# A change to a kernel

A Trainium2 kernel in raw Bass. Each change is traced through the code before it is run; then its result is given, and at the end why.

## The inputs

The reference program's inputs, by name, type and shape:

~~~text
L0_attn_x: float32 [16, 256, 128]
L0_attn_gamma_in: float32 [128]
L0_attn_Wq: float32 [128, 1024]
L0_attn_Wk: float32 [128, 1024]
L0_attn_Wv: float32 [128, 1024]
L0_attn_gnn_w: float32 [2, 64, 64]
L0_attn_gnn_b: float32 [2, 64]
L0_attn_lin_w: float32 [64, 64]
L0_attn_lin_b: float32 [64]
L0_attn_Wo: float32 [1024, 128]
L0_attn_gamma_out: float32 [128]
L0_ffn_norm_weight: float32 [128]
L0_ffn_router_weight: float32 [8, 128]
L0_ffn_gate_up_weight: float32 [8, 704, 128]
L0_ffn_down_weight: float32 [8, 128, 352]
L0_ffn_residual_alpha: float32 []
~~~

## The kernel

This version passes the check below. Parts that the changes do not touch are left out, as marked.

~~~python
from contextlib import ExitStack
import concourse.bass as bass
from concourse import mybir
P = 128
BATCHES, TOKENS, DIM = 16, 256, 128
HEADS, DHEAD = 16, 64
PAIRS = HEADS // 2
TILES = TOKENS // P
HD = HEADS * DHEAD
ALL = BATCHES * TOKENS
EXPERTS, HID = 8, 352
SORTED = BATCHES - 2
KEPT = BATCHES - SORTED
BT = KEPT * TILES
BLOCK = BT * P
CHOICES = 2
SIDE = TILES * CHOICES
ROOM = SORTED * TILES
STEPS = SORTED * SIDE + EXPERTS
UNROLL = 4
GROUPS = STEPS // UNROLL
SLOT_ROWS = (EXPERTS * ROOM + EXPERTS) * P
CLEAR = 8
CHUNKS = [(c, min(P, HID - c)) for c in range(0, HID, P)]
NC = len(CHUNKS)
EPS_LN, EPS_RMS = 1e-5, 1e-6
MASKED = -3.0e38
SCALE = DHEAD ** -0.5
f32, f32r, bf16, u32 = mybir.dt.float32, mybir.dt.float32r, mybir.dt.bfloat16, mybir.dt.uint32
ALU = mybir.AluOpType
ACT = mybir.ActivationFunctionType
X = mybir.AxisListType.X
assert STEPS % UNROLL == 0 and SLOT_ROWS % (CLEAR * P) == 0
class Signal:
    def __init__(self, sem, per):
        self.sem, self.per = sem, per
    def wait(self, engine, turn, k):
        engine.wait_ge(self.sem, turn * self.per + k)
def build_program(nc, x, wq, wk, wv, wvT, gnn_w, gnn_b, lin_wT, lin_b, wo, gamma_in, gamma_out,
# ... lines 40 to 42 left out
    def sb(name, shape, dt=f32, where=ctx):
        return where.enter_context(nc.sbuf_tensor(name, shape, dt))
    def sem(name):
        return ctx.enter_context(nc.semaphore(name))
    with ctx:
        bank = [ctx.enter_context(nc.psum_tensor(f"bank{i}", [P, 512], f32)) for i in range(8)]
# ... lines 49 to 108 left out
        def at(name, shape, dt=f32):
            return sb(name, shape, dt, attn)
# ... lines 111 to 184 left out
        d_max = Signal(sem("d_max"), 2 * PAIRS)
        a_exp = Signal(sem("a_exp"), 2 * PAIRS)
        d_e = Signal(sem("d_e"), PAIRS)
        d_w = Signal(sem("d_w"), PAIRS)
# ... lines 189 to 191 left out
        s_d, a_d = Signal(sem("s_d"), PAIRS), Signal(sem("a_d"), PAIRS)
# ... lines 193 to 195 left out
        s_f1, d_z1 = Signal(sem("s_f1"), PAIRS), Signal(sem("d_z1"), PAIRS)
# ... lines 197 to 207 left out
        s_pre = Signal(sem("s_pre"), 1)
        d_pl = Signal(sem("d_pl"), 6)
        z_free = Signal(sem("z_free"), 16 * SIDE)
        w_clear, d_tab, k_row, k_eq = sem("w_clear"), sem("d_tab"), sem("k_row"), sem("k_eq")
# ... lines 212 to 223 left out
        def xt(t):
            return slice(t * P, (t + 1) * P)
        def tokens(b):
            return bass.ds(b * TILES, TILES)
        SMALL_ALL = 17 * 16
        POWERS = (3, 9, 13)
        NORMED = 14
        GAP, ONE_HOT = 3, 7
        TABLES = 11
        LOGITS, PLACES = slice(0, TILES * EXPERTS), slice(0, (SIDE + 1) * EXPERTS)
        KEPT_Z = STEPS - 4
        LATE = 2
        def step(g, i):
            return g * UNROLL + i
        def live(g, i):
            return not isinstance(g, int) or 0 <= step(g, i) < STEPS
        def turn(g, i):
            return g + i // UNROLL, i % UNROLL
        def at_step(g, i):
            return bass.ds(step(g, i), 1)
        block = ctx.enter_context(nc.Block())
        @block.sync
        def _(sp):
# ... lines 247 to 276 left out
            def rows_of(regs, g):
                if isinstance(g, int) and not 0 <= g < GROUPS:
                    return None
                sp.load(regs, step_row[0:1, bass.ds(g * UNROLL, UNROLL)])
                return [sp.snap(r, min_val=0, max_val=SLOT_ROWS - P) for r in regs]
            def load(g, i, row):
                if live(g, i - UNROLL):
                    s_tz.wait(sp, step(g, i - UNROLL), 1)
                sp.dma_start(zin[:, i, :], slots[bass.ds(row, P), :]).then_inc(w_zin[i].sem, 16)
            def store(g, i, row):
                d_zout.wait(sp, step(g, i), 1)
                sp.dma_start(slots[bass.ds(row, P), :], zout[:, i, :]).then_inc(w_zout[i].sem, 16)
            def sorted_group(g):
                into, back = rows_of(load_reg, g), rows_of(store_reg, g - LATE)
                for i in range(UNROLL):
                    if into is not None:
                        load(g, i, into[i])
                    if back is not None:
                        store(g - LATE, i, back[i])
# ... lines 296 to 312 left out
        def _(pool):
# ... lines 314 to 339 left out
            def deviation(b, step, d_step):
                d_ln.wait(pool, b, d_step)
                nc.gpsimd.tensor_tensor(rstd[:, :], ve[:, :], half[:, 0:TILES], ALU.pow).then_inc(p_ln.sem, 1)
            def graph(b, n):
                s = n % 3
                d_w.wait(pool, b, n + 1)
                nc.gpsimd.tensor_tensor(ea[:, s], ea[:, s],
                                        wgt[:, s, 0:2].unsqueeze(2).to_broadcast([P, 2, P]), ALU.mult)
                nc.gpsimd.tensor_tensor(eb[:, s], eb[:, s],
                                        wgt[:, s, 2:4].unsqueeze(2).to_broadcast([P, 2, 2 * P]),
                                        ALU.mult).then_inc(p_g.sem, 1)
                nc.gpsimd.tensor_tensor(deg[:, s], den[:, s, :].unsqueeze(2).to_broadcast([P, 4, DHEAD]),
                                        rs[:, s, :].unsqueeze(2).to_broadcast([P, 4, DHEAD]),
                                        ALU.mult).then_inc(p_deg.sem, 1)
            def token_power(p, i):
                d_st.wait(pool, p, POWERS[i])
                nc.gpsimd.tensor_tensor(rs4[:, :], ve4[:, :], half[:, :], ALU.pow).then_inc(p_st.sem, 1)
            def scatter(p, c):
                nc.gpsimd.indirect_dma_start(slots, bass.IndirectOffsetOnAxis(ap=row_now[:, c:c + 1], axis=0),
                                             z4[:, c % TILES, :], None).then_inc(z_free.sem, 16)
            def phase2(b, before, after):
                if before is not None:
                    token_power(before, 0)
                if after is not None:
                    deviation(after, 0, 3)
                if before is not None:
                    token_power(before, 1)
                if after is not None:
                    deviation(after, 1, 7)
                if before is not None:
                    token_power(before, 2)
            def phase1(b, before):
                for n in range(PAIRS):
                    if before is not None and n == PAIRS - 3:
                        d_pl.wait(pool, before, 6)
                    graph(b, n)
                    if before is not None and n == PAIRS - 3:
                        scatter(before, 0)
                    if before is not None and n >= PAIRS - 3:
                        scatter(before, n - (PAIRS - 4))
                if before is not None:
                    z_free.wait(pool, before, z_free.per)
# ... lines 382 to 407 left out
        def _(pe):
            def product(o, st, mo, first, last, **more):
                nc_mm = nc.tensor.matmul
                return nc_mm(o, st, mo, start=first, stop=last, **more)
            def product3(o, st_hi, st_lo, mo_hi, mo_lo, first=True, last=True, **more):
                product(o, st_hi, mo_lo, first, False, **more)
                product(o, st_lo, mo_hi, False, False, **more)
                return product(o, st_hi, mo_hi, False, last, **more)
            def prepare_weights():
                pe.wait_ge(k_pool, 3)
                pe.wait_ge(w_w, 5 * 16)
                pe.wait_ge(w_small, SMALL_ALL)
                for g in range(PAIRS):
                    mm = product(bank[2 + g // 4][:, (g % 4) * P:(g % 4 + 1) * P], linT[:, :], wo_sb[:, g, :], True, True)
                mm.then_inc(k_pe, 1)
                for g in range(PAIRS):
                    mm = product(bank[4][:, 0:P], wvt[:, g, :], wo_sb[:, g, :], g == 0, g == PAIRS - 1)
                for g in range(PAIRS):
                    mm = product(bank[5][:, 0:1], wo_sb[:, g, :], lb[:, :], g == 0, g == PAIRS - 1)
                mm.then_inc(k_pe, 1)
            def x_transposed(b):
                d_ln.wait(pe, b, 8)
                for t in range(TILES):
                    mm = nc.tensor.transpose(bank[6][:, xt(t)], xn[:, t, :], ident[:, :])
                mm.then_inc(s_xt.sem, 1)
            def values(b, c, earlier):
                t, h = c // 2, c % 2
                if earlier is not None:
                    (d_z1, a_g1, a_g1, d_z2)[c].wait(pe, earlier, (PAIRS, PAIRS - 1, PAIRS, PAIRS - 1)[c])
                cols = slice(h * 512, (h + 1) * 512)
                product3(bank[1 + c][:, :], xt_hi[:, xt(t)], xt_lo[:, xt(t)],
                         v_hi[:, cols], v_lo[:, cols]).then_inc(s_v.sem, 1)
            def queries_keys(b, n):
                if n == 0:
                    a_xt.wait(pe, b, 1)
                    d_xt.wait(pe, b, 1)
                else:
                    a_qk.wait(pe, b, n)
                cols = slice(n * P, (n + 1) * P)
                product3(bank[0][:, 0:TOKENS], w_hi[:, 0, cols], w_lo[:, 0, cols], xt_hi[:, :], xt_lo[:, :])
                product3(bank[0][:, TOKENS:], w_hi[:, 1, cols], w_lo[:, 1, cols],
                         xt_hi[:, :], xt_lo[:, :]).then_inc(s_qk.sem, 1)
            def scores(b, n):
# ... lines 451 to 453 left out
                else:
                    a_exp.wait(pe, b, 2 * n - 1)
                q, k = qT[:, n % 2], kT[:, n % 2]
                product(bank[1][:, 0:2 * P], ident_bf[:, :], mask[:, :, :], True, False)
                product(bank[1][:, 0:2 * P], q[:, xt(0)], k[:, :, xt(0)], False, True).then_inc(s_s.sem, 1)
                if n >= 1:
                    a_exp.wait(pe, b, 2 * n)
                sb1 = bank[2][:, :].rearrange("p (h j) -> p h j", h=2)
                product(sb1[:, :, xt(1)], ident_bf[:, :], mask[:, :, :], True, False, skip_group_check=True)
                product(bank[2][:, :], q[:, xt(1)], k[:, :, :], False, True,
                        skip_group_check=True).then_inc(s_s.sem, 1)
            def transposes(b, n):
                s = n % 3
                p_g.wait(pe, b, n + 1)
                if n >= 1:
                    a_gt.wait(pe, b, n)
                else:
                    a_v.wait(pe, b, 4)
                for a in range(2):
                    nc.tensor.transpose(bank[3][:, a * TOKENS:a * TOKENS + P], ea[:, s, a, :], ident[:, :])
                    nc.tensor.transpose(bank[3][:, a * TOKENS + P:(a + 1) * TOKENS], eb[:, s, a, 0:P], ident[:, :])
                for a in range(2):
                    mm = nc.tensor.transpose(bank[4][:, a * P:(a + 1) * P], eb[:, s, a, P:], ident[:, :])
                mm.then_inc(s_t.sem, 1)
            def mixed(o, left, n):
                for tile, moving, cols in ((0, gt0, slice(0, TOKENS)), (1, gt1, slice(P, TOKENS))):
                    for a in range(2):
                        rows = slice(a * DHEAD, (a + 1) * DHEAD)
                        mm = product(o[rows, cols], left(tile, a), moving[:, n, a, :], tile == 0,
                                     tile == 1, skip_group_check=True)
                return mm
            def differences(b, n):
                a_gt.wait(pe, b, n + 1)
                if n == 0:
                    a_v.wait(pe, b, 4)
                else:
                    a_d.wait(pe, b, n)
                mixed(bank[5][:, 0:TOKENS], lambda t, a: vnat[:, t, n * P + a * DHEAD:n * P + (a + 1) * DHEAD], n)
                for t in range(TILES):
                    mm = nc.tensor.transpose(bank[5][:, TOKENS + t * P:TOKENS + (t + 1) * P],
                                             vnat[:, t, n * P:(n + 1) * P], ident[:, :])
                mm.then_inc(s_d.sem, 1)
            def degrees(b, n):
                p_deg.wait(pe, b, n + 1)
                if n >= 1:
                    d_a.wait(pe, b, n)
                for t in range(TILES):
                    mm = nc.tensor.transpose(
                        bank[6][:, xt(t)],
                        deg[:, n % 3, 2 * t:2 * t + 2, :].rearrange("p a c -> p (a c)"), ident[:, :])
                mm.then_inc(s_deg.sem, 1)
            def output_natural(b):
                d_yT.wait(pe, b, 1)
                for t in range(TILES):
                    mm = nc.tensor.transpose(bank[7][:, xt(t)], yT[:, xt(t)], ident[:, :])
                mm.then_inc(s_yn.sem, 1)
            def layer1(b, n):
                a_d.wait(pe, b, n + 1)
                if n >= 2:
                    d_z1.wait(pe, b, n - 1)
                product(bank[n % 2][:, 0:TOKENS], gw[:, 0, :], gvT[:, n, :], True, True).then_inc(s_f1.sem, 1)
            def layer2_in(b, n):
                a_f1.wait(pe, b, n + 1)
                if n >= 2:
                    a_g1.wait(pe, b, n - 1)
                for t in range(TILES):
                    mm = product(bank[2 + n % 2][:, xt(t)], f1T[:, n % 4, xt(t)], gw[:, 1, :], True, True)
                mm.then_inc(s_g1.sem, 1)
            def layer2(b, n):
                a_g1.wait(pe, b, n + 1)
                if n >= 2:
                    d_z2.wait(pe, b, n - 1)
                mixed(bank[4 + n % 2][:, 0:TOKENS],
                      lambda t, a: g1[:, n % 2, t, a * DHEAD:(a + 1) * DHEAD], n).then_inc(s_h2.sem, 1)
            def output_start(b, before):
                if before is not None:
                    d_y.wait(pe, before, 1)
                product3(bank[7][:, 0:TOKENS], cy_hi[:, :], cy_lo[:, :], xt_hi[:, :], xt_lo[:, :], last=False)
            def output_graph(b, n):
                a_f2.wait(pe, b, n + 1)
                product(bank[7][:, 0:TOKENS], lwo[:, n, :], f2T[:, n % 2, :], False, False)
            def output_attended(b, pairs):
                if pairs[0] == 0:
                    d_a.wait(pe, b, PAIRS)
                for n in pairs:
                    mm = product(bank[7][:, 0:TOKENS], wo_sb[:, n, :], aT[:, n, :], False, n == PAIRS - 1)
                if n == PAIRS - 1:
                    mm.then_inc(s_y.sem, 1)
            HALVES = (range(0, PAIRS // 2), range(PAIRS // 2, PAIRS))
            def phase1(b, before, tokens_of=None):
                for n in range(PAIRS + 2):
                    if n == PAIRS + 1:
                        layer1(b, 1)
                        if tokens_of is not None:
                            d_pl.wait(pe, tokens_of, 3)
                        output_start(b, before)
                    if n >= 2:
                        transposes(b, n - 2)
                    if n + 1 < PAIRS:
                        queries_keys(b, n + 1)
                    if n < PAIRS:
                        scores(b, n)
                    if tokens_of is not None:
                        if n == 1:
                            logits(tokens_of, bank[6])
                        if n == 2:
                            d_ch.wait(pe, tokens_of, 1)
                        if n == 4:
                            d_y.wait(pe, before, 1)
                            places(tokens_of)
                    if n == 0 and before is not None:
                        output_graph(before, PAIRS - 1)
                    if n <= 1 and before is not None:
                        output_attended(before, HALVES[n])
                    if n == PAIRS:
                        layer1(b, 0)
                    if n == PAIRS + 1:
                        layer2_in(b, 0)
                    if n >= 2:
                        differences(b, n - 2)
                        degrees(b, n - 2)
                    if n == 2 and before is not None:
                        output_natural(before)
            def phase2(b, before, after):
                for n in range(2, PAIRS + 2):
                    if n < PAIRS:
                        layer1(b, n)
                    if n - 1 < PAIRS:
                        layer2_in(b, n - 1)
                    layer2(b, n - 2)
                    if n >= 3:
                        output_graph(b, n - 3)
                    if after is not None:
                        if n == 7:
                            d_a.wait(pe, b, PAIRS)
                            x_transposed(after)
                        if n == 8:
                            d_z1.wait(pe, b, PAIRS - 1)
                            queries_keys(after, 0)
                        if n == 9:
                            for c in range(4):
                                values(after, c, b)
                    if before is not None and n == 9:
                        if after is not None:
                            d_xt.wait(pe, after, 1)
                        else:
                            d_a.wait(pe, b, PAIRS)
                        tokens_transposed(before, bank[6])
            def tokens_transposed(p, o):
                d_st.wait(pe, p, NORMED)
                for t in range(TILES):
                    mm = nc.tensor.transpose(o[:, xt(t)], z4[:, t, :], ident[:, :])
                mm.then_inc(s_zt.sem, 1)
            def logits(p, o):
                a_zt.wait(pe, p, 1)
                for t in range(TILES):
                    mm = product(o[:, t * EXPERTS:(t + 1) * EXPERTS], zT[:, xt(t)], rtT[:, :], True, True)
                mm.then_inc(s_lg.sem, 1)
            def places(p):
                d_ch.wait(pe, p, ONE_HOT)
                o = bank[7][:, PLACES].rearrange("p (c e) -> p c e", e=EXPERTS)
                product(o, before_bf[:, :], eq_bf[:, :, :], True, False, skip_group_check=True)
                for c in range(SIDE):
                    mm = product(o[:, c + 1:, :], ones_bf[:, :],
                                 eq_bf[:, c:c + 1, :].to_broadcast([P, SIDE - c, EXPERTS]), False, c == SIDE - 1,
                                 skip_group_check=True)
                mm.then_inc(s_pre.sem, 1)
            expert_reg = [pe.alloc_register(f"expert{i}") for i in range(2 * UNROLL)]
            def load_experts(g):
                first = min(g, 1) if isinstance(g, int) else 1
                n = UNROLL * (1 + first)
                pe.load(expert_reg[:n], step_expert[0:1, bass.ds((g - first) * UNROLL, n)])
                e = [pe.snap(r, min_val=0, max_val=EXPERTS - 1) for r in expert_reg[:n]]
                return {i - first * UNROLL: v for i, v in enumerate(e)}
            def slots_transposed(g, i):
                if not live(g, i):
                    return
                q, s = turn(g, i)
                w_zin[s].wait(pe, q, 16)
                nc.tensor.transpose(bank[4][:, 0:P], zin[:, s, :], ident[:, :]).then_inc(s_tz.sem, 1)
            def sorted_gate_up(g, i, expert):
                if not live(g, i):
                    return
                j = step(g, i)
                e = expert[i]
                d_zlo.wait(pe, j, 1)
                if live(g, i - 2):
                    d_hid.wait(pe, step(g, i - 2), 1)
                def half_of(w, part):
                    return w[:, bass.ds(e, 1), part * HID:(part + 1) * HID].rearrange("p o h -> p (o h)")
                for part in range(2):
                    mm = product3(bank[2 * part + i % 2][:, 0:HID], sz_hi[:, i % 2, :], sz_lo[:, i % 2, :],
                                  half_of(gu_hi, part), half_of(gu_lo, part))
                    if part == 0:
                        mm.then_inc(s_gu.sem, 1)
                mm.then_inc(s_gu.sem, 1)
            def hidden_transposed(g, i):
                if not live(g, i):
                    return
                d_hid.wait(pe, step(g, i), 1)
                if live(g, i - 2):
                    a_ht.wait(pe, step(g, i - 2), 1)
                for c in range(NC):
                    mm = nc.tensor.transpose(bank[5 + i % 2][:, xt(c)], shid[:, i % 2, xt(c)], ident[:, :])
                mm.then_inc(s_ht.sem, 1)
            def sorted_down(g, i, expert):
                if not live(g, i):
                    return
                e = expert[i]
                a_ht.wait(pe, step(g, i), 1)
                if live(g, i - 1):
                    d_zout.wait(pe, step(g, i - 1), 1)
                for c in range(NC):
                    mm = product(bank[7][:, 0:DIM], shT[:, i % 2, c, :],
                                 dn[:, bass.ds(e, 1), c, :].rearrange("p o d -> p (o d)"), c == 0, c == NC - 1)
                mm.then_inc(s_down.sem, 1)
            def sorted_group(g):
                expert = load_experts(g)
                for i in range(UNROLL):
                    sorted_gate_up(g, i, expert)
                    if live(g, i + 1):
                        d_zlo.wait(pe, step(g, i + 1), 1)
                    kept_tokens(g, i)
                    slots_transposed(g, i + 2)
                    if isinstance(g, int) and g == 0 and i == 0:
                        output_natural(BATCHES - 1)
                        d_y.wait(pe, BATCHES - 1, 1)
# ... lines 681 to 683 left out
            def kept_tokens(g, i):
                if isinstance(g, int):
                    j = step(g, i)
                    if j == 1:
                        logits(BATCHES - 2, bank[4])
                        d_ch.wait(pe, BATCHES - 2, 1)
                    if j == KEPT_Z:
                        tokens_transposed(BATCHES - 1, bank[4])
                        a_zt.wait(pe, BATCHES - 1, 1)
                    if j == KEPT_Z + 1:
                        logits(BATCHES - 1, bank[4])
                        d_ch.wait(pe, BATCHES - 1, 1)
# ... lines 696 to 709 left out
            def gate_up(i):
                e, c = i // NC, i % NC
                at_, n = CHUNKS[c]
                for part, o, done in ((0, bank[i % 2], s_gt), (1, bank[2 + i % 2], s_up)):
                    cols = slice(part * HID + at_, part * HID + at_ + n)
                    if part == 0 and i >= 2:
                        pe.wait_ge(a_sg, i - 1)
                    if part == 1 and i >= 2:
                        pe.wait_ge(d_h, i - 1)
                    product3(o[0:n, :], gu_hi[:, e, cols], gu_lo[:, e, cols],
                             zt[:, 0, :], zt[:, 1, :]).then_inc(done, 1)
            def down(e):
                pe.wait_ge(d_h, (e + 1) * NC)
                if e >= 2:
                    pe.wait_ge(d_acc, e - 1)
                for t in range(BT):
                    for c, (_, n) in enumerate(CHUNKS):
                        mm = product(bank[4 + e % 2][:, xt(t)], hT[0:n, e % 2, c, xt(t)], dn[0:n, e, c, :],
                                     c == 0, c == NC - 1)
                mm.then_inc(s_dn, 1)
            def every_expert():
                pe.wait_ge(d_zt, 2 * KEPT)
                d_hid.wait(pe, STEPS, 0)
                for i in range(EXPERTS * NC):
                    gate_up(i)
                    if i == 0:
                        a_ht.wait(pe, STEPS, 0)
                        pe.wait_ge(d_comb, KEPT)
                    if i % NC == 0 and i > 0:
                        down(i // NC - 1)
                down(EXPERTS - 1)
# ... lines 741 to 755 left out
                output_attended(BATCHES - 1, half_)
            slots_transposed(0, 0)
            d_zlo.wait(pe, 0, 1)
            slots_transposed(0, 1)
            sorted_stage()
            every_expert()
        @block.scalar
        def _(act):
            def copy(o, i, **more):
                return nc.scalar.activation(o, i, ACT.Copy, **more)
            def prepare_weights():
                act.wait_ge(k_pe, 1)
                copy(lwo[:, 0:4, :], bank[2][:, :].rearrange("p (g n) -> p g n", g=4))
                copy(lwo[:, 4:8, :], bank[3][:, :].rearrange("p (g n) -> p g n", g=4))
                act.wait_ge(k_pe, 2)
                copy(yb[:, :], bank[5][:, 0:1]).then_inc(k_act, 1)
            def x_high(b, earlier):
                s_xt.wait(act, b, 1)
                if earlier is not None:
                    s_f1.wait(act, earlier, PAIRS)
                copy(xt_hi[:, :], bank[6][:, 0:TOKENS], scale=gin[:, :]).then_inc(a_xt.sem, 1)
            def values(b, c):
                s_v.wait(act, b, c + 1)
                t, h = c // 2, c % 2
                copy(vnat[:, t, h * 512:(h + 1) * 512], bank[1 + c][:, :]).then_inc(a_v.sem, 1)
            def queries_keys(b, n):
                s_qk.wait(act, b, n + 1)
                copy(qT[:, n % 2, :], bank[0][:, 0:TOKENS])
                for a in range(2):
                    rows = slice(a * DHEAD, (a + 1) * DHEAD)
                    done = copy(kT[rows, n % 2, a, :], bank[0][rows, TOKENS:], scale=SCALE)
                done.then_inc(a_qk.sem, 1)
            def exps(b, n, t):
                d_max.wait(act, b, 2 * n + 1 + t)
                s, width = n % 3, (t + 1) * P
                e = eb if t else ea
                for a in range(2):
                    i = 2 * t + a
                    done = nc.scalar.activation(e[:, s, a, :], bank[1 + t][:, a * width:(a + 1) * width], ACT.Exp,
                                                bias=nmax[:, s, i:i + 1], accum_out=ssum[:, s, i:i + 1])
                done.then_inc(a_exp.sem, 1)
            def graph(b, n):
                s_t.wait(act, b, n + 1)
                copy(gt0[:, n, :, :], bank[3][:, :].rearrange("p (a i) -> p a i", a=2))
                copy(gt1[:, n, :, :], bank[4][:, 0:2 * P].rearrange("p (a i) -> p a i", a=2)).then_inc(a_gt.sem, 1)
            def differences(b, n):
                s_d.wait(act, b, n + 1)
                copy(gvT[:, n, :], bank[5][:, 0:TOKENS])
                copy(vT[:, n, :], bank[5][:, TOKENS:]).then_inc(a_d.sem, 1)
            def gelu1(b, n):
                d_z1.wait(act, b, n + 1)
                nc.scalar.activation(f1T[:, n % 4, :], z1[:, n % 2, :], ACT.Gelu,
                                     bias=gb[:, 0:1]).then_inc(a_f1.sem, 1)
            def layer2_in(b, n):
                s_g1.wait(act, b, n + 1)
                copy(g1[:, n % 2, :, :],
                     bank[2 + n % 2][:, 0:TOKENS].rearrange("p (t d) -> p t d", t=TILES)).then_inc(a_g1.sem, 1)
            def gelu2(b, n):
                d_z2.wait(act, b, n + 1)
                nc.scalar.activation(f2T[:, n % 2, :], z2[:, n % 2, :], ACT.Gelu,
                                     bias=gb[:, 1:2]).then_inc(a_f2.sem, 1)
            def phase1(b, tokens_of=None):
                for n in range(PAIRS + 2):
                    if n >= 2:
                        graph(b, n - 2)
                    if n + 1 < PAIRS:
                        queries_keys(b, n + 1)
                    if n < PAIRS:
                        exps(b, n, 0)
                        exps(b, n, 1)
                    if n >= PAIRS:
                        gelu1(b, n - PAIRS)
                    if n >= 2:
                        differences(b, n - 2)
                    if tokens_of is not None and n == 2:
                        shares_ratio(tokens_of)
            def phase2(b, before, after):
                layer2_in(b, 0)
                for n in range(2, PAIRS + 2):
                    if n < PAIRS:
                        gelu1(b, n)
                    if n - 1 < PAIRS:
                        layer2_in(b, n - 1)
                    if n == 8 and after is not None:
                        x_high(after, b)
                    if after is not None and n == 9:
                        queries_keys(after, 0)
                    gelu2(b, n - 2)
                    if after is not None and n == 9:
                        for c in range(4):
                            values(after, c)
                    if before is not None and n == 9:
                        tokens_transposed(before, bank[6])
            def tokens_transposed(p, o):
                s_zt.wait(act, p, 1)
                copy(zT[:, :], o[:, 0:TOKENS], scale=normw[:, :]).then_inc(a_zt.sem, 1)
            def shares_ratio(p):
                d_ch.wait(act, p, GAP)
                nc.scalar.activation(ratio[:, :], gap[:, :], ACT.Exp, scale=-1.0).then_inc(a_ratio.sem, 1)
            def slots_high(g, i):
                if not live(g, i):
                    return
                s_tz.wait(act, step(g, i), 1)
                if live(g, i - 2):
                    s_gu.wait(act, 2 * step(g, i - 2), 2)
                copy(sz_hi[:, i % 2, :], bank[4][:, 0:P], scale=normw[:, :]).then_inc(a_zh.sem, 1)
            def silu(g, i):
                if not live(g, i):
                    return
                s_gu.wait(act, 2 * step(g, i), 1)
                if live(g, i - 2):
                    d_hid.wait(act, step(g, i - 2), 1)
                nc.scalar.activation(ssg[:, i % 2, :], bank[i % 2][:, 0:HID], ACT.Silu).then_inc(a_silu.sem, 1)
            def hidden_transposed(g, i):
                if not live(g, i):
                    return
                s_ht.wait(act, step(g, i), 1)
                if live(g, i - 2):
                    s_down.wait(act, step(g, i - 2), 1)
                copy(shT[:, i % 2, :, :],
                     bank[5 + i % 2][:, 0:NC * P].rearrange("p (c n) -> p c n", c=NC)).then_inc(a_ht.sem, 1)
            def sorted_group(g):
                for i in range(UNROLL):
                    silu(g, i)
                    if isinstance(g, int) and step(g, i) == KEPT_Z:
                        tokens_transposed(BATCHES - 1, bank[4])
                    slots_high(g, i + 2)
                    hidden_transposed(g, i - 1)
                    if isinstance(g, int) and step(g, i) == 4:
                        shares_ratio(BATCHES - 2)
            def sorted_stage():
                slots_high(0, 0)
                slots_high(0, 1)
                for g in range(2):
                    sorted_group(g)
                with act.Fori(2, GROUPS - 1) as g:
                    sorted_group(g)
                sorted_group(GROUPS - 1)
                hidden_transposed(GROUPS, -1)
            def every_expert():
                for i in range(EXPERTS * NC):
                    n = CHUNKS[i % NC][1]
                    act.wait_ge(s_gt, i + 1)
                    if i >= 2:
                        act.wait_ge(d_h, i - 1)
                    nc.scalar.activation(sg[0:n, i % 2, :], bank[i % 2][0:n, :], ACT.Silu).then_inc(a_sg, 1)
            act.wait_ge(w_small, SMALL_ALL)
            act.wait_ge(k_pool, 2)
            prepare_weights()
            x_high(0, None)
            queries_keys(0, 0)
            for c in range(4):
                values(0, c)
            phase1(0)
            phase2(0, None, 1)
            phase1(1)
            with act.Fori(1, BATCHES - 1) as b:
                phase2(b, b - 1, b + 1)
                phase1(b + 1, b - 1)
            phase2(BATCHES - 1, BATCHES - 2, None)
            sorted_stage()
            shares_ratio(BATCHES - 1)
            every_expert()
        @block.vector
        def _(dve):
            V = nc.vector
            def prepare_weights():
                dve.wait_ge(k_pool, 3)
                V.tensor_copy(ident_bf[:, :], ident[:, :])
                V.tensor_copy(before_bf[:, :], before_f[:, :])
                for a in range(2):
                    V.tensor_copy(mask[:, a, :], maskf[:, :])
                dve.wait_ge(w_w, 5 * 16)
                V.tensor_copy(v_hi[:, :], raw[:, 2, :])
# ... lines 930 to 937 left out
                dve.wait_ge(k_pe, 2)
                V.tensor_copy(cy_hi[:, :], bank[4][:, 0:P]).then_inc(k_dve, 1)
                dve.wait_ge(k_dve, 3)
                V.tensor_tensor(cy_lo[:, :], bank[4][:, 0:P], cy_hi[:, :].bitcast(f32),
                                ALU.subtract).then_inc(k_dve, 1)
                dve.wait_ge(k_act, 1)
                dve.wait_ge(w_small, SMALL_ALL)
                dve.wait_ge(k_dve, 4)
                V.tensor_scalar(alph[:, :], alph[:, :], -0.5, 2.0, ALU.max, ALU.min).then_inc(k_dve, 1)
            def wait_ahead(signal, turn, k):
                signal.wait(dve, turn, k)
                V.memset(hold[:, :], 0.0)
            def stats(b, src, step):
                for t in range(TILES):
                    done = V.bn_stats(stat[:, t, :], src(t))
                done.then_inc(d_ln.sem, 1)
            def aggregate(b, step):
                wait_ahead(d_ln, b, step)
                for t in range(TILES):
                    done = V.bn_aggr(mv_[:, t, :], stat[:, t, :])
                done.then_inc(d_ln.sem, 1)
                d_ln.wait(dve, b, step + 1)
                V.tensor_scalar(ve[:, :], mv_[:, :, 1], EPS_LN, None, ALU.add).then_inc(d_ln.sem, 1)
            def normalise(b, step, power, o, src):
                p_ln.wait(dve, b, power)
                for t in range(TILES):
                    done = V.tensor_scalar(o[:, t, :], src(t), mv_[:, t, 0:1], rstd[:, t:t + 1],
                                           ALU.subtract, ALU.mult)
                done.then_inc(d_ln.sem, 1)
            def x_tile(b):
                return lambda t: x_all[:, bass.ds(b * TILES + t, 1), :].rearrange("p o d -> p (o d)")
            def norm_step(b, i):
                if i == 0:
                    stats(b, x_tile(b), 0)
                if i == 1:
                    aggregate(b, 1)
                if i == 2:
                    normalise(b, 3, 1, xh, x_tile(b))
                if i == 3:
                    wait_ahead(d_ln, b, 4)
                    stats(b, lambda t: xh[:, t, :], 4)
                if i == 4:
                    aggregate(b, 5)
                if i == 5:
                    normalise(b, 7, 2, xn, lambda t: xh[:, t, :])
            def x_low(b):
                a_xt.wait(dve, b, 1)
                V.scalar_tensor_tensor(xt_lo[:, :], bank[6][:, 0:TOKENS], gin[:, :],
                                       xt_hi[:, :].bitcast(f32), ALU.mult, ALU.subtract).then_inc(d_xt.sem, 1)
            def maxima(b, n, t):
                s_s.wait(dve, b, 2 * n + 1 + t)
                width = (t + 1) * P
                V.tensor_reduce(nmax[:, n % 3, 2 * t:2 * t + 2],
                                bank[1 + t][:, 0:2 * width].rearrange("p (a j) -> p a j", a=2), X, ALU.max,
                                negate=True).then_inc(d_max.sem, 1)
            def adjacency(b, n):
                s = n % 3
                a_exp.wait(dve, b, 2 * n + 2)
                V.reciprocal(rs[:, s, :], ssum[:, s, :])
                for a in range(2):
                    V.scalar_tensor_tensor(ea[:, s, a, :], ident[:, :], ssum[:, s, a:a + 1], ea[:, s, a, :],
                                           ALU.mult, ALU.max, accum_out=den[:, s, a:a + 1])
                for a in range(2):
                    done = V.scalar_tensor_tensor(eb[:, s, a, :], idw[:, :], ssum[:, s, 2 + a:3 + a],
                                                  eb[:, s, a, :], ALU.mult, ALU.max,
                                                  accum_out=den[:, s, 2 + a:3 + a])
                done.then_inc(d_e.sem, 1)
                d_e.wait(dve, b, n + 1)
                V.reciprocal(wgt[:, s, :], den[:, s, :]).then_inc(d_w.sem, 1)
            def difference(b, n):
                a_d.wait(dve, b, n + 1)
                V.tensor_tensor(dT[:, :], gvT[:, n, :], vT[:, n, :], ALU.subtract).then_inc(d_d.sem, 1)
            def attended(b, n):
                d_d.wait(dve, b, n + 1)
                s_deg.wait(dve, b, n + 1)
                V.tensor_tensor(aT[:, n, :], bank[6][:, 0:TOKENS], dT[:, :], ALU.mult).then_inc(d_a.sem, 1)
            def output_bias(b):
                s_y.wait(dve, b, 1)
                V.tensor_scalar(yT[:, :], bank[7][:, 0:TOKENS], yb[:, :], None, ALU.add).then_inc(d_yT.sem, 1)
            def output_kept(b):
                s_yn.wait(dve, b, 1)
                V.tensor_copy(y_all[:, tokens(b), :],
                              bank[7][:, 0:TOKENS].rearrange("p (t d) -> p t d", t=TILES)).then_inc(d_y.sem, 1)
            def phase1(b, before, tokens_of=None):
                for n in range(PAIRS + 2):
                    if n >= 3:
                        difference(b, n - 3)
                        attended(b, n - 3)
                    if 0 <= n - 1 < PAIRS:
                        adjacency(b, n - 1)
                    if n < PAIRS:
                        maxima(b, n, 0)
                        maxima(b, n, 1)
                    if n == 2 and before is not None:
                        output_bias(before)
                    if n == 3 and before is not None:
                        output_kept(before)
                    if tokens_of is not None:
                        routing(tokens_of, n)
                    if n >= PAIRS:
                        layer1_out(b, n - PAIRS)
                        if before is not None:
                            norm_tokens(before, n - PAIRS)
                difference(b, PAIRS - 1)
                attended(b, PAIRS - 1)
            def layer1_out(b, n):
                s_f1.wait(dve, b, n + 1)
                V.tensor_tensor(z1[:, n % 2, :], bank[n % 2][:, 0:TOKENS], vT[:, n, :], ALU.add).then_inc(d_z1.sem, 1)
            def layer2_out(b, n):
                s_h2.wait(dve, b, n + 1)
                V.tensor_tensor(z2[:, n % 2, :], bank[4 + n % 2][:, 0:TOKENS], f1T[:, n % 4, :],
                                ALU.add).then_inc(d_z2.sem, 1)
            def phase2(b, before, after):
                for n in range(2, PAIRS + 2):
                    if n < PAIRS:
                        layer1_out(b, n)
                    if n == 8 and after is not None:
                        x_low(after)
                    layer2_out(b, n - 2)
                    if after is not None:
                        norm_step(after, n - 2)
                    else:
                        split_gate_up(n - 2)
                        step_table(n - 2)
                    if before is not None:
                        for i in NORM_STEPS[n - 2]:
                            norm_tokens(before, i)
            NORM_STEPS = ((2, 3), (4, 5), (6,), (7, 8), (9, 10), (), (11,), ())
            def split_gate_up(e):
                dve.wait_ge(w_gu[e % 2], 16 * (e // 2 + 1))
                V.tensor_copy(gu_hi[:, e, :], raw_gu[:, e % 2, :]).then_inc(k_gu, 1)
                dve.wait_ge(k_gu, 2 * e + 1)
                V.tensor_tensor(gu_lo[:, e, :], raw_gu[:, e % 2, :], gu_hi[:, e, :].bitcast(f32),
                                ALU.subtract).then_inc(k_gu, 1)
            class Steps:
                def __init__(self, steps, turn, n):
                    self.steps, self.turn, self.n = steps, turn, n
                def done(self, ins):
                    self.n += 1
                    ins.then_inc(self.steps.sem, 1)
                def ready(self):
                    self.steps.wait(dve, self.turn, self.n)
                def ready_ahead(self):
                    wait_ahead(self.steps, self.turn, self.n)
            def norm_tokens(p, step):
                now = tokens(p)
                x1 = x_all[:, now, :]
                def tile(whole, t):
                    return whole[:, bass.ds(p * TILES + t, 1), :].rearrange("p o d -> p (o d)")
                def moments(src, s):
                    if s.n:
                        s.ready_ahead()
                    for t in range(TILES):
                        last = V.bn_stats(st4[:, t, :], tile(src, t))
                    s.done(last)
                def variances(s):
                    s.ready_ahead()
                    for t in range(TILES):
                        last = V.bn_aggr(mv4[:, t, :], st4[:, t, :])
                    s.done(last)
                    s.ready()
                    s.done(V.tensor_scalar(ve4[:, :], mv4[:, :, 1], EPS_LN, None, ALU.add))
                def normalised(src, s, power):
                    p_st.wait(dve, p, power)
                    for t in range(TILES):
                        last = V.tensor_scalar(t4[:, t, :], tile(src, t), mv4[:, t, 0:1], rs4[:, t:t + 1],
                                               ALU.subtract, ALU.mult)
                    s.done(last)
                if step == 0:
                    d_y.wait(dve, p, 1)
                    V.memset(hold[:, :], 0.0)
                    moments(y_all, Steps(d_st, p, 0))
                elif step == 1:
                    variances(Steps(d_st, p, 1))
                elif step == 2:
                    normalised(y_all, Steps(d_st, p, 3), 1)
                elif step == 3:
                    s = Steps(d_st, p, 4)
# ... lines 1116 to 1176 left out
                    def w(r):
                        return share[:, bass.ds(p, 1), r, :].rearrange("p o t -> p (o t)")
# ... lines 1179 to 1188 left out
            def place_tokens(p):
                s_pre.wait(dve, p, 1)
                pre = bank[7][:, PLACES].rearrange("p (c e) -> p c e", e=EXPERTS)
                s = Steps(d_pl, p, 0)
                s.done(V.tensor_tensor(place[:, :, :], pre[:, 0:SIDE, :],
                                       next_row[:, :].unsqueeze(1).to_broadcast([P, SIDE, EXPERTS]), ALU.add))
# ... lines 1195 to 1202 left out
                s.done(V.tensor_copy(row_now[:, :], row_f[:, :]))
                assert s.n == d_pl.per
            def routing(p, n):
                if n in (1, 2):
                    choose(p, n - 1, bank[6])
                if n == 3:
                    choose(p, 2)
                if n == 5:
                    place_tokens(p)
            def step_table(i):
                each = [P, STEPS, EXPERTS]
                def then(ins):
                    ins.then_inc(d_tab, 1)
                if i == 0:
                    d_pl.wait(dve, SORTED, 0)
                    then(V.tensor_tensor(used[:, :], next_row[:, :], first_row[:, :], ALU.subtract))
                    dve.wait_ge(d_tab, 1)
# ... lines 1220 to 1249 left out
            def slots_low(g, i):
                if not live(g, i):
                    return
                a_zh.wait(dve, step(g, i), 1)
                V.scalar_tensor_tensor(sz_lo[:, i % 2, :], bank[4][:, 0:P], normw[:, :],
                                       sz_hi[:, i % 2, :].bitcast(f32), ALU.mult, ALU.subtract).then_inc(d_zlo.sem, 1)
            def sorted_hidden(g, i):
                if not live(g, i):
                    return
                s_gu.wait(dve, 2 * step(g, i), 2)
                a_silu.wait(dve, step(g, i), 1)
                if live(g, i - 2):
                    s_ht.wait(dve, step(g, i - 2), 1)
                V.tensor_tensor(shid[:, i % 2, 0:HID], bank[2 + i % 2][:, 0:HID], ssg[:, i % 2, :],
                                ALU.mult).then_inc(d_hid.sem, 1)
            def slots_out(g, i):
                if not live(g, i):
                    return
                q, s = turn(g, i)
                s_down.wait(dve, step(g, i), 1)
                if live(g, i - UNROLL):
                    w_zout[s].wait(dve, q, 0)
                V.tensor_copy(zout[:, s, :], bank[7][:, 0:DIM]).then_inc(d_zout.sem, 1)
            def kept_split(p):
                m = p - SORTED
                cols = slice(m * TOKENS, (m + 1) * TOKENS)
                a_zt.wait(dve, p, 1)
                V.tensor_copy(zt[:, 0, cols], zT[:, :]).then_inc(d_zt, 1)
                dve.wait_ge(d_zt, 2 * m + 1)
                V.tensor_tensor(zt[:, 1, cols], zT[:, :], zt[:, 0, cols].bitcast(f32), ALU.subtract).then_inc(d_zt, 1)
            def kept_weights(p):
                m = p - SORTED
                d_ch.wait(dve, p, d_ch.per)
                for r in range(CHOICES):
                    last = V.tensor_tensor(eq[:, r, :, :], eq[:, r, :, :],
                                           share[:, p, r, :].unsqueeze(2).to_broadcast([P, TILES, EXPERTS]), ALU.mult)
                last.then_inc(k_eq, 1)
                dve.wait_ge(k_eq, m + 1)
                V.tensor_tensor(comb[:, m * TILES:(m + 1) * TILES, :], eq[:, 0, :, :], eq[:, 1, :, :],
                                ALU.add).then_inc(d_comb, 1)
            def sorted_group(g):
                for i in range(UNROLL):
                    sorted_hidden(g, i)
                    if isinstance(g, int) and step(g, i) == 1:
                        choose(BATCHES - 2, 0, bank[4])
                    if isinstance(g, int) and step(g, i) == KEPT_Z + 1:
                        choose(BATCHES - 1, 0, bank[4])
                    slots_low(g, i + 2)
                    if isinstance(g, int) and g == 0 and i == 0:
                        output_kept(BATCHES - 1)
                    slots_out(g, i - 2)
# ... lines 1301 to 1332 left out
            def hidden(i):
                e, c = i // NC, i % NC
                n = CHUNKS[c][1]
                dve.wait_ge(a_sg, i + 1)
                dve.wait_ge(s_up, i + 1)
                if c == 0 and e >= 2:
                    dve.wait_ge(s_dn, e - 1)
                V.tensor_tensor(hT[0:n, e % 2, c, :], bank[2 + i % 2][0:n, :], sg[0:n, i % 2, :],
                                ALU.mult).then_inc(d_h, 1)
            def add_expert(e):
                dve.wait_ge(s_dn, e + 1)
                if e > 0:
                    dve.wait_ge(d_acc, e)
                for t in range(BT):
                    src = x_all[:, ROOM + t, :] if e == 0 else acc[:, t, :]
                    last = V.scalar_tensor_tensor(acc[:, t, :], bank[4 + e % 2][:, xt(t)], comb[:, t, e:e + 1], src,
                                                  ALU.mult, ALU.add)
                last.then_inc(d_acc, 1)
            def finish(q):
                dve.wait_ge(w_got[q % UNROLL], 2 * 16 * (q // UNROLL + 1))
                b, t = q // TILES, q % TILES
                for r in range(CHOICES):
                    if r > 0:
                        dve.wait_ge(d_fin, 2 * q + r)
                    V.scalar_tensor_tensor(x_all[:, q, :], got[:, q % UNROLL, r, :], share[:, b, r, t:t + 1],
                                           x_all[:, q, :], ALU.mult, ALU.add).then_inc(d_fin, 1)
            def every_expert():
                q = 0
                for i in range(EXPERTS * NC):
                    hidden(i)
                    if i % NC == 1 and i > NC:
                        add_expert(i // NC - 1)
                    if i >= 3:
                        finish(q)
                        q += 1
                add_expert(EXPERTS - 1)
                for q in range(q, ROOM):
                    finish(q)
# ... lines 1371 to 1387 left out
def kernel(**inputs):
# ... lines 1389 to 1401 left out
    args = {n: nc.dram_tensor(f"in_{n}", v.shape, f32, kind="ExternalInput").ap() for n, v in given.items()}
    slots = nc.dram_tensor("slots", (SLOT_ROWS, DIM), f32, kind="Internal").ap()
    out = nc.dram_tensor("out", (ALL, DIM), f32, kind="ExternalOutput").ap()
# ... lines 1405 to 1408 left out
~~~

## The check

Each version is built for the chip and then run in the instruction-level simulator with its race detector on. The run must end, and the outputs must be finite and agree with the reference within bounds. A version can fail by a data race, a semaphore race, a deadlock, NaN or inf, wrong values, a read of memory that it has not written, or a refusal by the build. The simulator fills memory that was never written with NaN and refuses most reads of bytes that still belong to an earlier tile.

## Change 1, to the kernel above

~~~diff
--- before.py
+++ after.py
@@ -543,10 +543,7 @@
             def phase1(b, before, tokens_of=None):
                 for n in range(PAIRS + 2):
                     if n == PAIRS + 1:
-                        layer1(b, 1)
-                        if tokens_of is not None:
-                            d_pl.wait(pe, tokens_of, 3)
-                        output_start(b, before)
+                        layer2_in(b, 0)
                     if n >= 2:
                         transposes(b, n - 2)
                     if n + 1 < PAIRS:
@@ -567,8 +564,12 @@
                         output_attended(before, HALVES[n])
                     if n == PAIRS:
                         layer1(b, 0)
+                        layer1(b, 1)
+                        if tokens_of is not None:
+                            d_pl.wait(pe, tokens_of, 3)
+                        output_start(b, before)
                     if n == PAIRS + 1:
-                        layer2_in(b, 0)
+                        layer1(b, 2)
                     if n >= 2:
                         differences(b, n - 2)
                         degrees(b, n - 2)
@@ -576,7 +577,7 @@
                         output_natural(before)
             def phase2(b, before, after):
                 for n in range(2, PAIRS + 2):
-                    if n < PAIRS:
+                    if 2 < n < PAIRS:
                         layer1(b, n)
                     if n - 1 < PAIRS:
                         layer2_in(b, n - 1)
@@ -587,10 +588,9 @@
                         if n == 7:
                             d_a.wait(pe, b, PAIRS)
                             x_transposed(after)
-                        if n == 8:
+                        if n == 9:
                             d_z1.wait(pe, b, PAIRS - 1)
                             queries_keys(after, 0)
-                        if n == 9:
                             for c in range(4):
                                 values(after, c, b)
                     if before is not None and n == 9:
@@ -838,10 +838,9 @@
                         layer2_in(b, n - 1)
                     if n == 8 and after is not None:
                         x_high(after, b)
+                    gelu2(b, n - 2)
                     if after is not None and n == 9:
                         queries_keys(after, 0)
-                    gelu2(b, n - 2)
-                    if after is not None and n == 9:
                         for c in range(4):
                             values(after, c)
                     if before is not None and n == 9:
@@ -1020,13 +1019,15 @@
                               bank[7][:, 0:TOKENS].rearrange("p (t d) -> p t d", t=TILES)).then_inc(d_y.sem, 1)
             def phase1(b, before, tokens_of=None):
                 for n in range(PAIRS + 2):
+                    if 0 <= n - 1 < PAIRS:
+                        adjacency(b, n - 1)
                     if n >= 3:
                         difference(b, n - 3)
-                        attended(b, n - 3)
-                    if 0 <= n - 1 < PAIRS:
-                        adjacency(b, n - 1)
                     if n < PAIRS:
                         maxima(b, n, 0)
+                    if n >= 3:
+                        attended(b, n - 3)
+                    if n < PAIRS:
                         maxima(b, n, 1)
                     if n == 2 and before is not None:
                         output_bias(before)
~~~

### Trace

1. The diff, hunk by hunk.
 - PE `phase1`, n == PAIRS+1: `layer1(b, 1)`, the `d_pl` wait and `output_start` leave; `layer2_in(b, 0)` moves ahead of `transposes` (banks 2, 3, 4).
 - PE, n == PAIRS: `layer1(b, 1)` (bank 1), the `d_pl` wait and `output_start` (bank 7) arrive. At n == PAIRS+1, `layer1(b, 2)` (bank 0) arrives.
 - PE `phase2`: `layer1(b, 2)` is skipped; `queries_keys(after, 0)` moves from n=8 to n=9.
 - ACT `phase2`: `gelu2` goes before `queries_keys(after, 0)`.
 - DVE `phase1`: order becomes adjacency, difference, maxima 0, attended, maxima 1. Semaphores `d_w`, `d_d`, `d_max`, `d_a`.

2. Counts: does each `layer1` still run once? n=0 and 1 run at PE n=8, n=2 at PE n=9, and `2 < n < PAIRS` gives 3..7. That makes eight `s_f1` increments in the same order, so the totals hold.

3. DVE order, deadlock. Middle trip n=5: `adjacency(4)` waits `a_exp` 10, which follows `maxima(4, 1)` one trip earlier. `maxima(5, 0)` waits `s_s` 11; PE issues that after `transposes(3)` (`p_g` 4, from `adjacency(3)` at DVE n=4). `attended(2)` waits `s_deg` 3, from PE n=4. `degrees(3)` at PE n=5 waits `d_a` 3, after `maxima(5, 0)`, whose scores PE has already issued. `maxima(5, 1)` needs the second scores, also issued earlier. No cycle. `dT` is rewritten by `difference(n-3)` only after the earlier `attended`.

4. `layer2_in(b, 0)` at n=9 waits `a_f1` 1. ACT posts it at n=8 after `graph(6)`, which needs `s_t` 7 from PE n=8, and `d_z1` 1, which needs the first `layer1`. All are issued beforehand. Its bank 2 was last read by `exps(7, 1)`, ahead of `gelu1(0)` on ACT's FIFO. Closed.

5. `layer1(b, 2)` into bank 0 waits `a_d` 3 and `d_z1` 1, so the earlier z1 read of bank 0 is finished. Closed.

6. `layer1(b, 1)` at n=8 writes `bank[n % 2]` = bank 1. The previous user is `scores(b, 7)`, tile 0, at PE n=7; its readers are `maxima(7, 0)` and `exps(7, 0)`, which reads `bank[1 + t]`. What makes PE stand behind those readers? Its own waits are `a_d.wait(pe, b, n + 1)` = 2, and nothing more since n < 2.

7. PE waits between `scores(7)` tile 0 and this write:
 - second tile: `a_exp` 14, which is `exps(6, 1)`;
 - `differences(5)`: `a_gt` 6 and `a_d` 5. ACT posts these in `graph(5)` at the start of its n=7 and in `differences(4)` at its n=6, both before `exps(7, 0)`;
 - `degrees(5)`: `p_deg` 6 and `d_a` 5;
 - `transposes(6)`: `p_g` 7 and `a_gt` 6;
 - `layer1(0)`: `a_d` 1.

8. DVE's side: `d_a` 5 is `attended(4)`, now behind `maxima(7, 0)` at DVE n=7. That wait does cover the vector reader.

9. ACT's side: `p_g` 7 comes from Pool `graph(6)`, which waits `d_w` 7, from `adjacency(6)`, which waits `a_exp` 14. Nothing in that chain needs `a_exp` 15. The first ACT signals after `exps(7, 0)` are `a_exp` 15 and 16, `a_d` 6 (`differences(5)`) and `a_gt` 7 (`graph(6)`). PE waits on none of them before the moved product. The omitted lines in `scores` precede its first product, so they cannot wait for that product's reader.

10. In the earlier placement, `differences(6)` at n=8 stood in front with `a_gt.wait(pe, b, n + 1)` = 7, and ACT runs `graph(6)` after `exps(7, *)`. The move took `layer1(b, 1)` in front of that wait. The Trainium skill's PSUM page says TensorE writing and ScalarE reading one bank and quadrant must be semaphore-guarded; here the write also covers columns 0..255, exactly those that `exps(7, 0)` reads.

11. The rest. `output_start` at n=8 keeps its `d_pl` 3 and `d_y` waits on bank 7; place_tokens runs at DVE n=5, so no cycle. In `phase2`, `gelu2(7)` waits `d_z2` 8, fed by `layer2(7)`, which PE issues before `queries_keys(after, 0)`; the following `output_graph(6)` needs only `a_f2` 7. No deadlock there.

12. Weighing: the single fault is bank 1, PE's `layer1(b, 1)` against ACT's `exps(b, 7, 0)`, missing in every batch starting with `phase1(0)`. Timing might hide it, as Pool's `graph(6)` takes a while, but no semaphore orders the pair, and a race detector should report it in the first batch.

Verdict before the run: it fails with a data race (chance of passing: 4 in 100).

### Result

The version failed with a data race.

~~~text
PsumBankConflict: PSUM bank conflict (core 0): PE WRITE(bank1) and the earlier Activation READ(bank1) both use PSUM bank 1, partitions 0-31, and nothing orders them: the earlier instruction is Activation instruction #84 and engine PE is only synchronized with Activation instructions through #82.
Prior Instruction I-3620 : ACT Activation out=[dt.float32@ea_set+384:[[768, 128], [1, 128]], dt.float32@ssum_set+5:[[12, 128], [1, 1]]] in=[dt.float32@bank1_set+128:[[512, 128], [1, 128]], dt.float32@nmax_set+5:[[12, 128], [1, 1]], 1, 0] func=ActivationFunctionType.Exp  update:S[a_exp]++1
Current Instruction I-1075 :  PE Matmult wait:S[a_d]>=2 out=[dt.float32@bank1_set:[[512, 128], [1, 256]]] in=[dt.float32@gvT_set+256:[[2048, 128], [1, 256]], dt.float32@gw_set:[[256, 128], [1, 128]]] start_tensor_calc=True stop_tensor_calc=True tile_size=(128, 128) tile_position=(0, 0)  update:S[s_f1]++1
~~~

## Trying a fix

Steps 6 to 10 found it: Activation #84 is the second half of `exps(b, 7, 0)`, and PE's `S[a_d]>=2` is `layer1(b, 1)`'s only wait. Activation #82 ends `graph(5)`. The earlier product needs `a_exp` 15; waiting there keeps its new place.

~~~diff
--- before.py
+++ after.py
@@ -565,4 +565,5 @@
                     if n == PAIRS:
                         layer1(b, 0)
+                        a_exp.wait(pe, b, 2 * PAIRS - 1)
                         layer1(b, 1)
                         if tokens_of is not None:
~~~

`a_exp` 15 is posted by the last read of `exps(b, 7, 0)`, itself behind `maxima(b, 7, 0)`, so both readers of bank 1 are finished. Increment 16 follows 15 on the same engine, so the count is safe. Those scores are issued at PE n=7 and `graph(5)` has its transposes, so no cycle appears. The other moved products keep covering waits; a fault hidden by the early stop is the remaining risk. Chance of passing: 90 in 100.

The patched version passed the check.

The run confirms that the added wait removes the reported conflict and that the patched version ends with outputs in bounds; it was not run on a chip. This cures the fault: `a_exp` 15 is posted by the last conflicting read. It gives up only the overlap of `layer1(b, 1)`, and what PE issues behind it, with `exps(b, 7, 0)`. Placing the product behind `differences(b, 6)` would also order it, but later. No hunk was tested alone.

## Why change 1 failed

The deciding rule, from the message and the Trainium skill's PSUM page, is that two engines on one bank and quadrant need ordering. Before the change, `differences(b, 6)` protected this write with its wait for `graph(b, 6)`, which follows the exps on ACT.

On a chip (not run) nothing orders them either. An overlap raises `PSUM_COLLISION` and spoils reads, and an early write replaces scores.

The trace in hindsight. The forecast before the first run was right. Steps 6 to 10 decided it, and they hold: they followed PE's waits up to the moved product and named the lost guard. The patched version keeps the other moves of the change, and it passed. Step 9 mentioned left-out lines in `scores`, but those come before the product whose reader matters, so the finding did not rest on them. No second fault showed.

To carry over. When a TensorE write is moved ahead of a neighbour in the same queue, list the waits that neighbour carried and check that every other engine's access, read or write, to the same PSUM bank and quadrant is still ordered against it; here the vector reader was covered and the scalar reader was not.
